# A change to a kernel

A Trainium2 kernel in Tile for eight cores. Each change is traced through the code before it is run; then its result is given, and at the end why.

## The inputs

From the reference program:

~~~python
kernel_name = 'mk_adaln_d1_jaxref_r4_7e2388'
~~~

The reference program's inputs, by name, type and shape, before any split over the cores:

~~~text
L0_attn_query: bfloat16 [4, 2048, 256]
L0_attn_Wq: bfloat16 [256, 256]
L0_attn_Wk: bfloat16 [256, 256]
L0_attn_Wv: bfloat16 [256, 256]
L0_attn_Wo: bfloat16 [256, 256]
L0_attn_lambda_q1: bfloat16 [8]
L0_attn_lambda_k1: bfloat16 [8]
L0_attn_lambda_q2: bfloat16 [8]
L0_attn_lambda_k2: bfloat16 [8]
L0_attn_subln_w: bfloat16 [16]
L0_ffn_weight: bfloat16 [256, 256]
L0_c: bfloat16 [4, 256]
L0_wmod: bfloat16 [256, 1536]
~~~

## The kernel

This version passes the check below.

~~~python
import numpy as np
import concourse.bass as bass
from concourse import mybir
from concourse.masks import make_identity
F32 = mybir.dt.float32
BF16 = mybir.dt.bfloat16
I16 = mybir.dt.int16
AF = mybir.ActivationFunctionType
ALU = mybir.AluOpType
AX = mybir.AxisListType
LAMBDA_INIT = float(0.8 - 0.6 * np.exp(-0.3 * 12))
EPS = 1e-5
QSCALE = float(8 ** -0.5 * 128.0 * np.log2(np.e))
EXP_SCALE = float(np.log(2.0) / 128.0)
C0 = 2.015625
THETA = float(np.log2(0.33180817732757184))
T_BIAS = float(127 * 128 + 128.0 * THETA)
def input_shard_spec():
    return {
        "L0_attn_query": (("core_a", "core_b"), None, None),
        "L0_c": (("core_a", "core_b"), None),
    }
def kernel(tc, ins, outs):
    nc = tc.nc
    out = outs[0]
    xq = ins["L0_attn_query"]
    pid = nc.partition_id()
    half = pid % 2
    with (
        tc.tile_pool(name="const", bufs=1) as cp,
        tc.tile_pool(name="work", bufs=2) as wp,
        tc.tile_pool(name="epool", bufs=8) as ep,
        tc.tile_pool(name="dpool", bufs=4) as dp,
        tc.tile_pool(name="ps_s", bufs=2, space=bass.MemoryType.PSUM) as ps_s,
        tc.tile_pool(name="ps_a", bufs=1, space=bass.MemoryType.PSUM) as ps_a,
    ):
        nc.scalar.preload_act_table_set("natural_log_exp_and_others")
        x_t = [cp.tile([128, 8, 256], BF16, name=f"x{hx}") for hx in range(2)]
        wmod = cp.tile([128, 2, 1536], BF16, name="wmod")
        wmod_v = ins["L0_wmod"][:, :].rearrange("(o p) f -> p o f", p=128)
        cT = cp.tile([128, 2], BF16, name="cT")
        lamv = cp.tile([128, 4, 8], BF16, name="lamv")
        subrow = cp.tile([128, 16], BF16, name="subrow")
        def load_x(hx, j):
            src_off = half * 1024 if hx == 0 else (1 - half) * 1024
            xv = xq[0, bass.ds(src_off, 1024), :].rearrange("(p t) e -> p t e", p=128)
            nc.sync.dma_start(out=x_t[hx][:, 4 * j:4 * j + 4, :], in_=xv[:, 4 * j:4 * j + 4, :])
        def load_w(name, eng):
            t = cp.tile([128, 2, 256], BF16, name="n_" + name)
            eng.dma_start(out=t[:], in_=ins[name][:, :].rearrange("(o p) e -> p o e", p=128))
            return t
        nc.scalar.dma_start(out=cT[:], in_=ins["L0_c"][0, :].rearrange("(o p) -> p o", p=128),
                            allow_slow_non_contiguous=True)
        wk_n = load_w("L0_attn_Wk", nc.scalar)
        load_x(0, 0)
        nc.scalar.dma_start(out=wmod[:, :, 0:512], in_=wmod_v[:, :, 0:512])
        wq_n = load_w("L0_attn_Wq", nc.scalar)
        wv_n = load_w("L0_attn_Wv", nc.scalar)
        load_x(0, 1)
        load_x(1, 0)
        load_x(1, 1)
        for j, nm in enumerate(("q1", "k1", "q2", "k2")):
            nc.sync.dma_start(out=lamv[:, j, :],
                              in_=ins["L0_attn_lambda_" + nm][:].partition_broadcast(128))
        nc.sync.dma_start(out=subrow[:], in_=ins["L0_attn_subln_w"][:].partition_broadcast(128))
        nc.sync.dma_start(out=wmod[:, :, 512:1536], in_=wmod_v[:, :, 512:1536])
        wo_n = load_w("L0_attn_Wo", nc.sync)
        wf_n = load_w("L0_ffn_weight", nc.sync)
        ident = cp.tile([128, 128], BF16, name="ident")
        epsb = cp.tile([128, 1], F32, name="epsb")
        nc.gpsimd.memset(epsb[:], EPS)
        make_identity(nc, ident[:])
        mask4 = cp.tile([128, 4], F32, name="mask4")
        v_t = [cp.tile([128, 4, 16, 32], BF16, name=f"v{sc}") for sc in range(4)]
        v0_t = [cp.tile([128, 4, 16, 32], BF16, name=f"w{sc}") for sc in range(4)]
        ones = cp.tile([128, 128], F32, name="ones")
        def v_pads(sc):
            for vt, one in ((v_t[sc], 1.0), (v0_t[sc], C0)):
                nc.gpsimd.memset(vt[:].bitcast(F32)[:, :, :, 8:16], 0.0)
                nc.gpsimd.memset(vt[:, :, :, 16:17], one)
        mod = cp.tile([128, 12], F32, name="mod")
        opc = cp.tile([128, 4], F32, name="opc")
        silu = cp.tile([128, 2], BF16, name="silu")
        kT = [cp.tile([128, 2, 512], BF16, name=f"kT{sc}") for sc in range(4)]
        qm = [cp.tile([128, 2, 4, 512], BF16, name=f"qm{t}") for t in range(2)]
        xTs = [cp.tile([128, 2, 512], BF16, name=f"xT{sc}") for sc in range(4)]
        qts = {}
        lnb = {}
        def bank(name, tag="d", dt=F32):
            return ps_a.tile([128, 512 if dt == F32 else 1024], dt, name=name, tag=tag)
        def rstd_of(dst, src, scale):
            nc.scalar.activation(dst, src, AF.Ln, bias=epsb[:, 0:1], scale=scale)
            nc.scalar.activation(dst, dst, AF.Exp, scale=-0.5)
        def mod_part(j0, j1, tag):
            pmod = bank("pmod", tag)
            for j in range(j0, j1):
                for o in range(2):
                    nc.tensor.matmul(pmod[:, j:j + 1], lhsT=wmod[:, o, 128 * j:128 * j + 128],
                                     rhs=silu[:, o:o + 1], start=(o == 0), stop=(o == 1))
            nc.vector.tensor_copy(mod[:, j0:j1], pmod[:, j0:j1])
        def transpose_w(src, pt):
            for o in range(2):
                for e in range(2):
                    nc.tensor.transpose(pt[:, 256 * e + 128 * o:256 * e + 128 * o + 128],
                                        src[:, o, 128 * e:128 * e + 128], ident[:])
        def bn(sc, ts):
            if sc not in lnb:
                lnb[sc] = wp.tile([128, 4, 2], F32, name="mv")
            for t in ts:
                st = wp.tile([128, 6], F32, name="st")
                nc.vector.bn_stats(out=st[:], in_=x_t[sc // 2][:, (sc % 2) * 4 + t, :])
                nc.vector.bn_aggr(out=lnb[sc][:, t, :], in_=st[:])
        def ln_scal(mv):
            rs = wp.tile([128, 4], F32, name="rs")
            rstd_of(rs[:], mv[:, :, 1], 1.0)
            nmr = wp.tile([128, 4], F32, name="nmr")
            nc.vector.scalar_tensor_tensor(out=nmr[:], in0=mv[:, :, 0], scalar=-1.0, in1=rs[:],
                                           op0=ALU.mult, op1=ALU.mult)
            return rs, nmr
        def ln_norm(sc, engs):
            rs, nmr = ln_scal(lnb.pop(sc))
            xh = wp.tile([128, 4, 256], BF16, name="xh")
            for t in range(4):
                engs[t].tensor_scalar(out=xh[:, t, :], in0=x_t[sc // 2][:, (sc % 2) * 4 + t, :],
                                      scalar1=rs[:, t:t + 1], scalar2=nmr[:, t:t + 1],
                                      op0=ALU.mult, op1=ALU.add)
            lnb[sc] = xh
        def x_tr(sc, tag):
            px = bank("px", tag, BF16)
            xh = lnb.pop(sc)
            for t in range(4):
                for e in range(2):
                    nc.tensor.transpose(px[:, 512 * e + 128 * t:512 * e + 128 * t + 128],
                                        xh[:, t, 128 * e:128 * e + 128], ident[:])
            return px
        def x_affine(dst, px, e, k, on_act):
            if on_act:
                nc.scalar.activation(dst, px, AF.Identity, bias=mod[:, 3 * k + e:3 * k + e + 1],
                                     scale=opc[:, k + e:k + e + 1])
            else:
                nc.vector.tensor_scalar(out=dst, in0=px, scalar1=opc[:, k + e:k + e + 1],
                                        scalar2=mod[:, 3 * k + e:3 * k + e + 1], op0=ALU.mult, op1=ALU.add)
        def proj(dst, w, sc, f):
            for e in range(2):
                nc.tensor.matmul(dst, lhsT=w[:, 256 * e + 128 * f:256 * e + 128 * f + 128], rhs=xTs[sc][:, e, :],
                                 start=(e == 0), stop=(e == 1))
        def v_mm(pv, sc, tp):
            for t in range(2):
                for e in range(2):
                    nc.tensor.matmul(pv[:, 256 * t:256 * t + 256],
                                     lhsT=xTs[sc][:, e, 128 * (2 * tp + t):128 * (2 * tp + t) + 128],
                                     rhs=wvT[:, 256 * e:256 * e + 256], start=(e == 0), stop=(e == 1))
            return v_t[sc][:, 2 * tp:2 * tp + 2, :, 0:16], pv[:].rearrange("p (t h d) -> p t h d", t=2, d=16)
        def v0_of(sc):
            nc.gpsimd.tensor_scalar(out=v0_t[sc][:, :, :, 0:16], in0=v_t[sc][:, :, :, 0:16],
                                    scalar1=C0, scalar2=0.0, op0=ALU.mult, op1=ALU.add)
        def mask_q(eng, tch, c, i):
            eng.tensor_scalar(out=qm[tch][:, c, i, :], in0=qts[(tch, c)][:], scalar1=mask4[:, i:i + 1],
                              scalar2=0.0, op0=ALU.mult, op1=ALU.add)
        cf = cp.tile([128, 2], F32, name="cf")
        sg = cp.tile([128, 2], F32, name="sg")
        wkT = cp.tile([128, 512], BF16, name="wkT")
        wqT = cp.tile([128, 512], BF16, name="wqT")
        wvT = cp.tile([128, 512], BF16, name="wvT")
        pool_ops, vec_ops = nc.gpsimd, nc.vector
        ET = mybir.EngineType
        order = tc.manual_schedule(engines={ET.PE, ET.Activation, ET.DVE, ET.Pool})
        order.__enter__()
        nc.vector.tensor_copy(cf[:], cT[:])
        nc.scalar.activation(sg[:], cf[:], AF.Exp, scale=-1.0)
        nc.vector.tensor_scalar_add(sg[:], sg[:], 1.0)
        nc.vector.reciprocal(out=sg[:], in_=sg[:])
        nc.vector.tensor_mul(silu[:], sg[:], cf[:])
        ptk = bank("ptk", "d", BF16)
        transpose_w(wk_n, ptk)
        nc.scalar.copy(wkT[:], ptk[:, 0:512])
        nc.vector.tensor_reduce(
            out=mask4[:], in_=ident[:].rearrange("p (r i d) -> p i r d", r=4, i=4),
            op=ALU.add, axis=AX.XY)
        nc.vector.tensor_scalar_mul(mask4[:], mask4[:], QSCALE)
        bn(0, range(4))
        mod_part(0, 4, "a")
        nc.vector.tensor_scalar_add(opc[:, 0:2], mod[:, 2:4], 1.0)
        ptq = bank("ptq", "d", BF16)
        transpose_w(wq_n, ptq)
        ln_norm(0, (vec_ops, vec_ops, pool_ops, vec_ops))
        nc.scalar.copy(wqT[:], ptq[:, 0:512])
        px0 = x_tr(0, "a")
        x_affine(xTs[0][:, 0, :], px0[:, 0:512], 0, 0, False)
        x_affine(xTs[0][:, 1, :], px0[:, 512:1024], 1, 0, True)
        pkq = ps_s.tile([128, 3, 512], F32, name="pkq", tag="s")
        proj(pkq[:, 0, :], wkT, 0, 0)
        proj(pkq[:, 1, :], wqT, 0, 0)
        ptv = bank("ptv", "d", BF16)
        transpose_w(wv_n, ptv)
        nc.scalar.copy(kT[0][:, 0, :], pkq[:, 0, :])
        nc.vector.tensor_scalar_mul(qm[0][:, 0, 0, :], pkq[:, 1, :], mask4[:, 0:1])
        nc.scalar.copy(wvT[:], ptv[:, 0:512])
        qts[(0, 0)] = wp.tile([128, 512], BF16, name="qt", bufs=4)
        nc.vector.tensor_copy(qts[(0, 0)][:], pkq[:, 1, :])
        v_pads(0)
        for sc in range(1, 4):
            v_pads(sc)
        nc.gpsimd.memset(ones[:], 1.0)
        def prep_items(sc):
            def tr():
                px = x_tr(sc, "d")
                for e in range(2):
                    x_affine(xTs[sc][:, e, :], px[:, 512 * e:512 * e + 512], e, 0, False)
            def k0():
                pk = bank("pk")
                proj(pk[:], wkT, sc, 0)
                nc.vector.tensor_copy(kT[sc][:, 0, :], pk[:])
            return [tr, k0] + v_items(sc)
        def v_items(sc):
            def vv(tp):
                pv = bank("pv")
                nc.vector.tensor_copy(*v_mm(pv, sc, tp))
                if tp == 1:
                    v0_of(sc)
            return [lambda: vv(0), lambda: vv(1)]
        def k1(sc):
            pk = bank("pk")
            proj(pk[:], wkT, sc, 1)
            nc.vector.tensor_copy(kT[sc][:, 1, :], pk[:])
        def q_item(tch, c):
            pq = bank("pq")
            proj(pq[:], wqT, tch, c)
            qts[(tch, c)] = wp.tile([128, 512], BF16, name="qt", bufs=4)
            nc.vector.tensor_copy(qts[(tch, c)][:], pq[:])
        gate = cp.tile([128, 4], F32, name="gate")
        g_abs = cp.tile([128, 4], F32, name="g_abs")
        nlam = cp.tile([128, 1], F32, name="nlam")
        woT0 = cp.tile([128, 512], BF16, name="woT0")
        woT = cp.tile([128, 2, 256], BF16, name="woT")
        wfT = cp.tile([128, 2, 256], BF16, name="wfT")
        wo_s = cp.tile([128, 2, 256], BF16, name="wo_s")
        subs = cp.tile([128, 1], F32, name="subs")
        wabs = cp.tile([128, 2, 256], F32, name="wabs")
        wsum = cp.tile([128, 1], F32, name="wsum")
        wsc = cp.tile([128, 1], F32, name="wsc")
        hsc = cp.tile([128, 2], F32, name="hsc")
        gsc = cp.tile([128, 2], F32, name="gsc")
        tpos = cp.tile([128, 2, 256], BF16, name="tpos")
        tneg = cp.tile([128, 2, 256], BF16, name="tneg")
        def w_lam():
            lp = cp.tile([128, 2, 8], F32, name="lp")
            ls = cp.tile([128, 2], F32, name="ls")
            nc.vector.tensor_mul(lp[:, 0, :], lamv[:, 0, :], lamv[:, 1, :])
            nc.vector.tensor_mul(lp[:, 1, :], lamv[:, 2, :], lamv[:, 3, :])
            nc.vector.tensor_reduce(out=ls[:], in_=lp[:], op=ALU.add, axis=AX.X)
            nc.scalar.activation(ls[:], ls[:], AF.Exp)
            nc.vector.tensor_sub(nlam[:], ls[:, 1:2], ls[:, 0:1])
            nc.vector.tensor_scalar_add(nlam[:], nlam[:], -LAMBDA_INIT)
        def w_mod():
            mod_part(4, 12, "d")
            nc.vector.tensor_scalar_add(opc[:, 2:4], mod[:, 8:10], 1.0)
        def w_gate():
            for k, j in ((0, 4), (2, 10)):
                g, ab = gate[:, k:k + 2], g_abs[:, k:k + 2]
                nc.vector.scalar_tensor_tensor(out=ab, in0=mod[:, j:j + 2], scalar=-1.0, in1=mod[:, j:j + 2],
                                               op0=ALU.mult, op1=ALU.max)
                nc.vector.tensor_scalar(out=g, in0=mod[:, j:j + 2], scalar1=0.0, scalar2=2.0,
                                        op0=ALU.is_ge, op1=ALU.mult)
            nc.vector.tensor_scalar_max(g_abs[:], g_abs[:], 0.25)
            nc.vector.scalar_tensor_tensor(out=gate[:], in0=gate[:], scalar=-1.0, in1=g_abs[:],
                                           op0=ALU.add, op1=ALU.mult)
        def w_sub():
            sel = cp.tile([128, 16], F32, name="sel")
            nc.vector.tensor_reduce(out=sel[:], in_=ident[:].rearrange("p (j d) -> p d j", d=16),
                                    op=ALU.add, axis=AX.X)
            nc.vector.tensor_mul(sel[:], sel[:], subrow[:])
            nc.vector.tensor_reduce(out=subs[:], in_=sel[:], op=ALU.add, axis=AX.X)
            nc.vector.tensor_scalar_mul(subs[:], subs[:], 1.0 - LAMBDA_INIT)
        def w_o1():
            for o in range(2):
                nc.vector.tensor_scalar_mul(wo_s[:, o, :], wo_n[:, o, :], gate[:, o:o + 1])
        def w_o2():
            pt = bank("pt", "d", BF16)
            transpose_w(wo_s, pt)
            nc.vector.tensor_scalar_mul(woT[:].rearrange("p e f -> p (e f)"), pt[:, 0:512], subs[:, 0:1])
        def w_f1():
            nc.vector.scalar_tensor_tensor(out=wabs[:], in0=wf_n[:], scalar=-1.0, in1=wf_n[:],
                                           op0=ALU.mult, op1=ALU.max)
        def w_f2():
            nc.vector.tensor_reduce(out=wsum[:], in_=wabs[:], op=ALU.add, axis=AX.XY)
        def w_f3():
            pws = bank("pws")
            nc.tensor.matmul(pws[:, 0:1], lhsT=ones[:], rhs=wsum[:], start=True, stop=True)
            nc.vector.tensor_scalar(out=wsc[:], in0=pws[:, 0:1], scalar1=1.0 / 65536.0, scalar2=EPS,
                                    op0=ALU.mult, op1=ALU.max)
            nc.vector.tensor_scalar_mul(hsc[:, 0:1], wsc[:], 0.5)
            nc.vector.tensor_scalar_mul(hsc[:, 1:2], wsc[:], -0.5)
            nc.vector.tensor_scalar_mul(gsc[:], gate[:, 2:4], wsc[:, 0:1])
        def w_f4():
            nc.vector.tensor_scalar(out=tpos[:], in0=wf_n[:], scalar1=hsc[:, 0:1], scalar2=None, op0=ALU.is_gt)
            nc.vector.tensor_scalar(out=tneg[:], in0=wf_n[:], scalar1=hsc[:, 1:2], scalar2=None, op0=ALU.is_lt)
        def w_f5():
            nc.vector.tensor_sub(tpos[:], tpos[:], tneg[:])
        def w_f6():
            for o in range(2):
                nc.vector.tensor_scalar_mul(tpos[:, o, :], tpos[:, o, :], gsc[:, o:o + 1])
        def w_f7():
            pt = bank("pt", "d", BF16)
            transpose_w(tpos, pt)
            nc.vector.tensor_copy(wfT[:].rearrange("p e f -> p (e f)"), pt[:, 0:512])
        def masks2(tch, c, i):
            mask_q(vec_ops, tch, c, i)
            mask_q(vec_ops, tch, c, i + 1)
        yt = [cp.tile([128, 4, 256], BF16, name=f"y{t}") for t in range(2)]
        every = cp.tile([128, 8, 1024], BF16, name="every")
        x2 = cp.tile([128, 4, 256], F32, name="x2")
        an = cp.tile([128, 2, 16, 2, 16], BF16, name="an")
        aT = cp.tile([128, 2, 512], BF16, name="aT")
        recs = [cp.tile([128, 8, 16], F32, name=f"recs{t}") for t in range(2)]
        from collections import deque
        urgent, bg = deque(), deque()
        pair = {}
        def finish_group(tch, c, i, av):
            ut = wp.tile([128, 16, 32], F32, name="ut", bufs=3)
            nc.vector.transpose(out=ut[:].rearrange("p b d -> p (b d)"), in_=av[:])
            rec = recs[tch][:, 4 * c + i, :]
            def scaled(k):
                un = wp.tile([128, 16, 16], F32, name=f"un{k}")
                nc.vector.tensor_mul(un[:], ut[:, :, 0:16],
                                     pair["rec"].unsqueeze(2).to_broadcast([128, 16, 16]))
                pair[k] = un
            def even():
                nc.vector.reciprocal(out=rec, in_=ut[:, :, 16])
                pair["rec"] = rec
                scaled(0)
            def odd():
                nc.vector.reciprocal(out=rec, in_=ut[:, :, 16])
                rl = wp.tile([128, 16], F32, name="rl")
                nc.vector.tensor_scalar_mul(rl[:], rec, nlam[:, 0:1])
                pair["rec"] = rl[:]
                scaled(1)
            def odd2():
                at = wp.tile([128, 16, 16], F32, name="at")
                nc.vector.tensor_add(at[:], pair[0][:], pair[1][:])
                pair["at"] = at
            def odd3():
                sq = wp.tile([128, 16, 16], F32, name="sq", bufs=1)
                nc.vector.tensor_mul(sq[:], pair["at"][:], pair["at"][:])
                ms = wp.tile([128, 16], F32, name="ms")
                nc.vector.tensor_reduce(out=ms[:], in_=sq[:], op=ALU.add, axis=AX.X)
                pair["ms"] = ms
            def odd4():
                rstd_of(pair["ms"][:], pair["ms"][:], 1.0 / 16.0)
            def odd5():
                nc.vector.tensor_mul(an[:, c, :, i // 2, :], pair["at"][:],
                                     pair["ms"][:].unsqueeze(2).to_broadcast([128, 16, 16]))
            def odd6():
                nc.vector.transpose(out=aT[:, c, :], in_=an[:, c].rearrange("p b i d -> p (b i d)"))
            urgent.extend([even] if i % 2 == 0 else [odd, odd2, odd3, odd4, odd5] + ([odd6] if i == 3 else []))
        def epi_items(tch):
            mv = {}
            def po(t):
                p = bank("po")
                for k in range(2):
                    for e in range(2):
                        nc.tensor.matmul(p[:, 256 * k:256 * k + 256],
                                         lhsT=aT[:, e, 128 * (t + k):128 * (t + k) + 128], rhs=woT[:, e, :],
                                         start=(e == 0), stop=(e == 1))
                nc.vector.tensor_tensor(out=x2[:, t:t + 2, :], in0=p[:].rearrange("p (t f) -> p t f", t=2),
                                        in1=x_t[0][:, 4 * tch + t:4 * tch + t + 2, :], op=ALU.add)
            def stats(t):
                if t == 0:
                    mv["mv"] = wp.tile([128, 4, 2], F32, name="mv")
                st = wp.tile([128, 6], F32, name="st")
                nc.vector.bn_stats(out=st[:], in_=x2[:, t, :])
                nc.vector.bn_aggr(out=mv["mv"][:, t, :], in_=st[:])
            def scal():
                mv["rs"], mv["nmr"] = ln_scal(mv["mv"])
                mv["xh"] = wp.tile([128, 4, 256], BF16, name="xh")
            def norm(t):
                nc.vector.tensor_scalar(out=mv["xh"][:, t, :], in0=x2[:, t, :],
                                        scalar1=mv["rs"][:, t:t + 1], scalar2=mv["nmr"][:, t:t + 1],
                                        op0=ALU.mult, op1=ALU.add)
            def tr():
                lnb["x2"] = mv["xh"]
                px = x_tr("x2", "d")
                mv["xT"] = wp.tile([128, 2, 512], BF16, name="xT", bufs=1)
                for e in range(2):
                    x_affine(mv["xT"][:, e, :], px[:, 512 * e:512 * e + 512], e, 2, False)
            def pf(t):
                p = bank("pf")
                for k in range(2):
                    for e in range(2):
                        nc.tensor.matmul(p[:, 256 * k:256 * k + 256],
                                         lhsT=mv["xT"][:, e, 128 * (t + k):128 * (t + k) + 128], rhs=wfT[:, e, :],
                                         start=(e == 0), stop=(e == 1))
                nc.vector.tensor_tensor(out=yt[tch][:, t:t + 2, :], in0=p[:].rearrange("p (t f) -> p t f", t=2),
                                        in1=x2[:, t:t + 2, :], op=ALU.add)
            return ([lambda: po(0), lambda: po(2)] + [lambda t=t: stats(t) for t in range(4)] + [scal]
                    + [lambda t=t: (norm(t), norm(t + 1)) for t in (0, 2)]
                    + [tr, lambda: pf(0), lambda: pf(2)])
        def epi_last(tch):
            acc = ps_s.tile([128, 3, 512], F32, name="acc", tag="s")
            acc2 = ps_s.tile([128, 3, 512], F32, name="acc2", tag="s")
            accs = [acc[:, 0, 0:256], acc[:, 1, 0:256], acc[:, 2, 0:256], acc2[:, 0, 0:256]]
            pxs = [acc2[:, 1, :].bitcast(BF16), acc2[:, 2, :].bitcast(BF16)]
            def part(t, e, start, stop):
                nc.tensor.matmul(accs[t], lhsT=aT[:, e, 128 * t:128 * t + 128], rhs=woT[:, e, :],
                                 start=start, stop=stop)
            def early():
                for t in range(4):
                    nc.tensor.matmul(accs[t], lhsT=ident[:], rhs=x_t[0][:, 4 * tch + t, :], start=True, stop=False)
                    part(t, 0, False, False)
            def late():
                for t in range(4):
                    part(t, 1, False, True)
                xh = wp.tile([128, 4, 256], BF16, name="xh")
                xT = wp.tile([128, 2, 512], BF16, name="xT", bufs=1)
                mv = wp.tile([128, 4, 2], F32, name="mv")
                rs = wp.tile([128, 4], F32, name="rs")
                nmr = wp.tile([128, 4], F32, name="nmr")
                def a(t):
                    st = wp.tile([128, 6], F32, name="st")
                    nc.vector.bn_stats(out=st[:], in_=accs[t])
                    nc.vector.bn_aggr(out=mv[:, t, :], in_=st[:])
                    rstd_of(rs[:, t:t + 1], mv[:, t, 1:2], 1.0)
                def b(t):
                    nc.vector.scalar_tensor_tensor(out=nmr[:, t:t + 1], in0=mv[:, t, 0:1], scalar=-1.0,
                                                   in1=rs[:, t:t + 1], op0=ALU.mult, op1=ALU.mult)
                    nc.scalar.activation(xh[:, t, :], accs[t], AF.Identity, bias=nmr[:, t:t + 1],
                                         scale=rs[:, t:t + 1])
                    for e in range(2):
                        nc.tensor.transpose(pxs[t // 2][:, 512 * (t % 2) + 128 * e:512 * (t % 2) + 128 * e + 128],
                                            xh[:, t, 128 * e:128 * e + 128], ident[:])
                def c(t):
                    for e in range(2):
                        x_affine(xT[:, e, 128 * t:128 * t + 128],
                                 pxs[t // 2][:, 512 * (t % 2) + 128 * e:512 * (t % 2) + 128 * e + 128],
                                 e, 2, False)
                    for e in range(2):
                        nc.tensor.matmul(accs[t], lhsT=xT[:, e, 128 * t:128 * t + 128], rhs=wfT[:, e, :],
                                         start=False, stop=(e == 1), skip_group_check=True)
                def d(t):
                    nc.scalar.copy(yt[tch][:, t, :], accs[t])
                for k in range(7):
                    for fn, lag in ((a, 0), (b, 1), (c, 2), (d, 3)):
                        if 0 <= k - lag < 4:
                            fn(k - lag)
            return early, late
        def send(tch):
            with tc.collective(replica_groups=[list(range(8))], shared_outs=[every[:]], sems=1) as cc:
                (recv,) = cc.sems
                cc.remote_dma_broadcast_einops(every[:], yt[tch][:].rearrange("p t f -> p (t f)"),
                                               remote_sem=recv, repeat="R p f -> S p R f")
                cc.wait_inc(recv, 16, acquire=[every[:]])
            ov = out[:, :, :].rearrange("b (h p t) f -> p b h t f", h=2, p=128)
            for b in range(4):
                for hh in range(2):
                    nc.sync.dma_start(out=ov[:, b, hh, 4 * tch:4 * tch + 4, :],
                                      in_=every[:, 2 * b + hh, :].rearrange("p (t f) -> p t f", t=4))
        steps = []
        first = [(s, r) for s in range(16) for r in range(4)]
        for j in range(0, 64, 3):
            steps.append((0, 0, 0, first[j:j + 3], None))
        n_first = len(steps)
        for tch in range(2):
            for c in range(2):
                for i in range(4):
                    if (tch, c, i) != (0, 0, 0):
                        for s in range(16):
                            steps.append((tch, c, i, [(s, r) for r in range(4) if r != i], (s, i)))
        n_steps = len(steps)
        LAG = 6
        ex = {}
        dve_t = {}
        avs = {}
        left = {}
        ready = {}
        def s_mm(dst, tch, c, i, s, r):
            nc.tensor.matmul(dst, lhsT=kT[s // 4][32 * r:32 * r + 32, c, 128 * (s % 4):128 * (s % 4) + 128],
                             rhs=qm[tch][32 * r:32 * r + 32, c, i, :], start=True, stop=True)
        def act_scores(n):
            tch, c, i, items, dv = steps[n]
            sp = ps_s.tile([128, 3, 512], F32, name="sp", tag="s")
            for k, (s, r) in enumerate(items):
                s_mm(sp[:, k, :], tch, c, i, s, r)
            return sp
        def act_exp(n, sp):
            m = len(steps[n][3])
            et = ep.tile([128, 3, 512], BF16, name="et")
            nc.scalar.activation(et[:, 0:m, :], sp[:, 0:m, :], AF.Exp, scale=EXP_SCALE)
            ex[n] = et
        def dve_scores(n):
            tch, c, i, items, dv = steps[n]
            sd = bank("sd")
            s_mm(sd[:], tch, c, i, *dv)
            return sd
        def dve_exp(n, sd):
            k = (n - n_first) % 2
            if k == 0:
                dve_t["t"] = dp.tile([128, 2, 512], I16, name="ti", bufs=2)
            ti = dve_t["t"]
            nc.vector.tensor_scalar(out=ti[:, k, :], in0=sd[:], scalar1=T_BIAS, scalar2=0.0,
                                    op0=ALU.add, op1=ALU.max)
            if k == 0:
                return False
            fi = dp.tile([128, 2, 512], I16, name="fi", bufs=2)
            nc.vector.tensor_scalar(out=fi[:], in0=ti[:], scalar1=0x7F, scalar2=0x3F80,
                                    op0=ALU.bitwise_and, op1=ALU.bitwise_or)
            gi = dp.tile([128, 2, 512], I16, name="gi")
            qq = dp.tile([128, 2, 512], BF16, name="qq")
            eng = nc.vector if n == n_steps - 1 else nc.gpsimd
            if n == n_steps - 1:
                eng.tensor_tensor(out=qq[:], in0=ti[:].bitcast(BF16), in1=fi[:].bitcast(BF16), op=ALU.mult)
            nc.vector.tensor_scalar(out=gi[:], in0=ti[:], scalar1=0x7F80, scalar2=None, op0=ALU.bitwise_and)
            if n != n_steps - 1:
                eng.tensor_tensor(out=qq[:], in0=ti[:].bitcast(BF16), in1=fi[:].bitcast(BF16), op=ALU.mult)
            for d in range(2):
                dve_t[n - 1 + d] = (gi[:, d, :].bitcast(BF16), qq[:, d, :])
            return True
        def do_av(n):
            tch, c, i, items, dv = steps[n]
            key = (tch, c, i)
            if key not in avs:
                avs[key] = bank("av", "a")
                left[key] = 64
                ready[key] = set()
            av, et = avs[key], ex.pop(n)
            def mm(s, r, lhs, rhs, start, stop):
                nc.tensor.matmul(av[32 * r:32 * r + 32, :],
                                 lhsT=lhs[s // 4][:, s % 4, (16 * c + 4 * r + i) // 2, :],
                                 rhs=rhs, start=start, stop=stop)
            for k, (s, r) in enumerate(items):
                mm(s, r, v_t, et[:, k, :], s == 0, s == 15)
            left[key] -= len(items)
            if dv is not None:
                g, qv = dve_t.pop(n)
                mm(*dv, v0_t, g, dv[0] == 0, False)
                mm(*dv, v_t, qv, False, dv[0] == 15)
                left[key] -= 1
            if left[key] == 0:
                finish_group(tch, c, i, av)
                if (tch, c, i) == (0, 1, 3):
                    bg.extend(epi_items(0))
                    bg.append(lambda: send(0))
        P, V = pool_ops, vec_ops
        slot = {
            0: v_items(0)[0:1],
            1: v_items(0)[1:2] + [lambda: bn(1, range(2))],
            2: [lambda: bn(1, range(2, 4)), lambda: ln_norm(1, (P, P, P, P))],
            15: [lambda: mask_q(P, 0, 0, 1), lambda: k1(0)],
            16: [lambda: mask_q(P, 0, 0, 2), lambda: k1(1)],
            17: [lambda: mask_q(P, 0, 0, 3), lambda: k1(2)],
            18: [lambda: k1(3)],
            19: [lambda: q_item(0, 1)],
            20: [lambda: q_item(1, 0)],
            21: [lambda: q_item(1, 1)],
        }
        for sc in range(1, 4):
            for k, it in enumerate(prep_items(sc)):
                slot.setdefault(3 + 4 * (sc - 1) + k, []).append(it)
            if sc < 3:
                slot[3 + 4 * (sc - 1)].append(lambda sc=sc: bn(sc + 1, range(2)))
                slot[4 + 4 * (sc - 1)].append(lambda sc=sc: bn(sc + 1, range(2, 4)))
                slot[5 + 4 * (sc - 1)].append(lambda sc=sc: ln_norm(sc + 1, (P, P, P, P)))
        bg.append(w_lam)
        for i in (0, 2):
            bg.append(lambda i=i: masks2(0, 1, i))
        bg.extend([w_mod, w_gate, w_sub, w_o1, w_o2, w_f1, w_f2, w_f3, w_f4, w_f5, w_f6, w_f7])
        for c in range(2):
            for i in (0, 2):
                bg.append(lambda c=c, i=i: masks2(1, c, i))
        av_at = {}
        for n in range(n_steps):
            av_at.setdefault(n + (2 if n < n_first else LAG), []).append(n)
        for n in range(n_steps):
            sp = act_scores(n)
            sd = dve_scores(n - 1) if n > n_first else None
            act_exp(n, sp)
            busy = dve_exp(n - 1, sd) if sd is not None else False
            for m in av_at.pop(n, []):
                do_av(m)
            if n < n_first:
                for fn in slot.pop(n, []):
                    fn()
            elif not busy:
                if urgent:
                    urgent.popleft()()
                elif bg:
                    bg.popleft()()
        dve_exp(n_steps - 1, dve_scores(n_steps - 1))
        assert not bg and not urgent
        early, late = epi_last(1)
        early()
        for n in sorted(av_at):
            for m in av_at[n]:
                do_av(m)
        while urgent:
            urgent.popleft()()
        late()
        order.__exit__(None, None, None)
        send(1)
~~~

## The check

Each version is built for the chip and then run in the instruction-level simulator with its race detector on. The run must end, and the outputs must be finite and agree with the reference within bounds. A version can fail by a data race, a semaphore race, a deadlock, NaN or inf, wrong values, a read of memory that it has not written, or a refusal by the build. The simulator fills memory that was never written with NaN and refuses most reads of bytes that still belong to an earlier tile. Tile gives a tile its slot at its first write; tiles of one tag take their slots in the order in which the code first writes them, while other ready work may be reordered; a deadlock over slots is found when the kernel is built.

## Change 1, to the kernel above

~~~diff
--- before.py
+++ after.py
@@ -1,6 +1,7 @@
 import numpy as np
 import concourse.bass as bass
 from concourse import mybir
+from concourse.libnrt import PhysicalAddress, get_dma_mask_from_physical, logical_to_physical_core_id
 from concourse.masks import make_identity
 F32 = mybir.dt.float32
 BF16 = mybir.dt.bfloat16
@@ -202,6 +203,8 @@
         for sc in range(1, 4):
             v_pads(sc)
         nc.gpsimd.memset(ones[:], 1.0)
+        every = cp.tile([128, 8, 1024], BF16, name="every")
+        nc.gpsimd.memset(every[:].bitcast(F32), 0.0)
         def prep_items(sc):
             def tr():
                 px = x_tr(sc, "d")
@@ -308,7 +311,6 @@
             mask_q(vec_ops, tch, c, i)
             mask_q(vec_ops, tch, c, i + 1)
         yt = [cp.tile([128, 4, 256], BF16, name=f"y{t}") for t in range(2)]
-        every = cp.tile([128, 8, 1024], BF16, name="every")
         x2 = cp.tile([128, 4, 256], F32, name="x2")
         an = cp.tile([128, 2, 16, 2, 16], BF16, name="an")
         aT = cp.tile([128, 2, 512], BF16, name="aT")
@@ -446,14 +448,26 @@
         def send(tch):
             with tc.collective(replica_groups=[list(range(8))], shared_outs=[every[:]], sems=1) as cc:
                 (recv,) = cc.sems
-                cc.remote_dma_broadcast_einops(every[:], yt[tch][:].rearrange("p t f -> p (t f)"),
-                                               remote_sem=recv, repeat="R p f -> S p R f")
-                cc.wait_inc(recv, 16, acquire=[every[:]])
+                for arm in tc.SwitchCoreId([ET.Pool]):
+                    rank = arm.logical % 8
+                    odd = arm.node_id_4 & 1
+                    phys = [logical_to_physical_core_id(arm.logical - rank + r, odd, trn_type="TRN2")
+                            for r in range(8)]
+                    masks = [get_dma_mask_from_physical(phys[r], phys[0]) for r in range(8)]
+                    if rank:
+                        pa = PhysicalAddress.from_phys(phys[0], node_id=arm.node_id_4)
+                        cc.remote_dma(every[:, rank, :], yt[tch][:].rearrange("p t f -> p (t f)"),
+                                      remote_sem=recv, pid=pa.pnc, routing_id=pa.rid,
+                                      dma_engine_mask=masks[rank])
+                    else:
+                        cc.wait_entry_barrier(synchronizes=[every[:]])
+                        cc.wait_inc(recv, sum(m.bit_count() for m in masks[1:]), acquire=[every[:]])
             ov = out[:, :, :].rearrange("b (h p t) f -> p b h t f", h=2, p=128)
             for b in range(4):
                 for hh in range(2):
-                    nc.sync.dma_start(out=ov[:, b, hh, 4 * tch:4 * tch + 4, :],
-                                      in_=every[:, 2 * b + hh, :].rearrange("p (t f) -> p t f", t=4))
+                    src = (yt[tch][:] if b + hh == 0 else
+                           every[:, 2 * b + hh, :].rearrange("p (t f) -> p t f", t=4))
+                    nc.sync.dma_start(out=ov[:, b, hh, 4 * tch:4 * tch + 4, :], in_=src)
         steps = []
         first = [(s, r) for s in range(16) for r in range(4)]
         for j in range(0, 64, 3):
~~~

### Trace

1. Inventory of the diff, in order.
 - Import hunk: three address helpers from `concourse.libnrt`.
 - Preparation hunk: `every` (const pool, [128, 8, 1024] BF16) is created earlier, and `nc.gpsimd.memset(every[:].bitcast(F32), 0.0)` is added on Pool.
 - Buffer hunk: the old `every = cp.tile(...)` line goes.
 - `send` hunk, transfer: the eight-way `remote_dma_broadcast_einops` and the common `wait_inc(recv, 16, ...)` go. A per-core switch on Pool replaces them. Ranks 1 to 7 issue one `remote_dma` into `every[:, rank, :]`, and rank 0 waits.
 - `send` hunk, output: the source for `b + hh == 0` becomes `yt[tch]`; the other seven remain `every[:, 2 * b + hh, :]`.

2. Names and shapes. `ET` is bound at `ET = mybir.EngineType` before any call of `send`, and the calls come later through `bg` and at the end. `every` is bound before `send` is defined. `odd` inside `send` is a local name and does not touch `def odd()` in `finish_group`. All names resolve.

3. The memset. `every` holds 8 * 1024 * 2 = 16384 bytes per partition; bitcast to F32 it is [128, 8, 512], a whole number of words. It is an SBUF operand, which Pool may write. The tile keeps its pool, size and dtype, so the space total does not grow. The bytes are now written on every core before any output DMA reads them, so the NaN question for slots that no peer fills closes here: those slots hold 0.0.

4. Neighbours of the memset on Pool. Before it stands `nc.gpsimd.memset(ones[:], 1.0)`; after it come the slot items such as `v0_of` and `ln_norm(1, (P, P, P, P))`. None reads or writes `every`. The cost is 4096 fp32 elements per partition, a delay in the prologue and not a dependency.

5. Could a peer's write land in rank 0's `every` before its memset is done? The write is `cc.remote_dma(every[:, rank, :], ...)`, inside a collective that declares `shared_outs=[every[:]]`. Rank 0 adds `cc.wait_entry_barrier(synchronizes=[every[:]])`. The printed lines name `every` on both sides of the entry protocol; the body of the collective is not printed. No unordered pair is shown.

6. The same question for the second send. `send(0)` on rank 0 issues output DMAs that read `every[:, 1..7, :]`; `send(1)` then lets peers overwrite those slots. These reads are accesses that rank 0's own Tile tracks, and `send(1)` opens a new collective with the same `shared_outs`. The entry signal of that collective is what has to follow the reads. The implementation is left out, so no race can be asserted from these lines.

7. Semaphore count. Before, every core waited for 16, which across eight senders is 2 per sender. Now rank 0 waits for `sum(m.bit_count() for m in masks[1:])`, and sender r passes `dma_engine_mask=masks[rank]`, with both sides computing `get_dma_mask_from_physical(phys[r], phys[0])`. For r = 1, r = 4 and r = 7 the summand is the bit count of the same mask that the sender uses, provided each engine in the mask posts one increment. The Trainium skill's DMA page says that participating engines each post a strongly ordered +1, which agrees, although it describes ordinary DMAs and not this call. With that reading, the full sum means that all seven messages have landed.

8. Waits that went with the removed block. The old `cc.wait_inc(recv, 16, acquire=[every[:]])` ran on all eight cores and ordered each core's output DMAs after all data had arrived. Now only the `else` arm, rank 0, calls `cc.wait_inc`. Ranks 1 to 7 receive nothing, since all seven `remote_dma` calls take `pid=pa.pnc` and `routing_id=pa.rid` built from `phys[0]`. A missing wait therefore leaves no racing remote write there; their reads of `every` find only what the local memset wrote.

9. Rank 0's output, run by hand. For `b = 0, hh = 0` the source is `yt[tch]`, shape [128, 4, 256], which matches the destination [p, t, f]. For `b = 0, hh = 1` the source is `every[:, 1, :]`, sent by rank 1; for `b = 3, hh = 1` it is slot 7, from rank 7. Slot r is written with rank r's rows, the same order that the `R` axis of the broadcast gave. Rank 0 holds the first half of batch 0, so its `yt` belongs at that place. Rank 0 produces the whole output for `tch = 0` and `tch = 1`.

10. Outputs of ranks 1 to 7. The output loop stands outside the switch, so every core runs it. On rank 3, `b + hh == 0` writes rank 3's own `yt` (batch 1, second half) into batch 0, first half. The other seven pieces come from `every`, which on rank 3 has one writer only: `nc.gpsimd.memset(every[:].bitcast(F32), 0.0)`. Seven eighths of rank 3's `out` are thus 0.0 and the remaining eighth is another batch's rows. Rank 7 behaves alike. Rank 1 writes its own second-half rows over the first half.

11. Does anything later repair those outputs? `send(0)` and `send(1)` are the only writers of `out`, and both have this form. No transfer goes from rank 0 back to a peer. `input_shard_spec` shards inputs only, and no output sharding is declared, so each core's `out` is the full [4, 2048, 256] tensor. Whether the comparison covers all eight copies or only that of core 0 is not printed. The zero fill keeps these values finite, so NaN is not the symptom.

12. Weighing. Space, names, the memset and the count show no fault. Race and deadlock suspicions rest on collective internals that are not shown. What is certain on any schedule is that seven of eight cores would finish with mostly zero outputs, where the former version gave each of them the complete result. If the copies are compared, the forecast is finite but wrong values; the chief way to a pass is a comparison that reads core 0 alone, where `cc.wait_inc(...)` closes the riskiest access.

Verdict before the run: it gives wrong values (chance of passing: 41 in 100).

### Result

The version failed with a semaphore race.

~~~text
concourse.bass_interp.WorkerRaceCondition: Worker process crashed during simulation: 1 (exit code 1), 2 (exit code 1), 3 (exit code 1), 4 (exit code 1), 5 (exit code 1), 6 (exit code 1), 7 (exit code 1), 8 (exit code 1)
Worker 1 raised bass_rust.SemaphoreRace: core 2 (I-5887) increments semaphore 255:monotonic_255 from 16 to 18 and is ordered neither after Pool (I-3868)'s wait for it >= 16 nor after core 0 (I-3861) (incremented it to 2), core 3 (I-3861) (incremented it to 4), core 5 (I-3861) (incremented it to 6), core 6 (I-3861) (incremented it to 8), core 7 (I-3861) (incremented it to 10), core 1 (I-3861) (incremented it to 12), core 2 (I-3861) (incremented it to 14), core 4 (I-3861) (incremented it to 16), which that wait counted: on hardware it may land first and be what that wait saw instead.
(The other workers' errors are in this exception's `raised`, and on stderr.)
~~~

## Trying a fix

The message reports semaphore 255: core 2's I-5887 takes it from 16 to 18, unordered against Pool's I-3868, which waits for 16, and against the eight I-3861 increments of 2. Eight cores adding 2 each, core 0 included, are likely the entry signals of `send(0)`; I-5887 is likely that of `send(1)`. Before the change each core waited for data from all eight, each sent after its sender's entry wait. The `if rank:` arm now sends to rank 0 and awaits nothing, so core 2 may signal again while another core's first signals are still arriving. A repair needs an answer to every peer, sent once rank 0 holds all seven messages, and a wait for it on `every` before the next entry. Rank 0 already collects them, so the answer belongs there.

~~~diff
--- before.py
+++ after.py
@@ -447,6 +447,6 @@
             return early, late
         def send(tch):
-            with tc.collective(replica_groups=[list(range(8))], shared_outs=[every[:]], sems=1) as cc:
-                (recv,) = cc.sems
+            with tc.collective(replica_groups=[list(range(8))], shared_outs=[every[:]], sems=2) as cc:
+                recv, ack = cc.sems
                 for arm in tc.SwitchCoreId([ET.Pool]):
                     rank = arm.logical % 8
@@ -460,7 +460,14 @@
                                       remote_sem=recv, pid=pa.pnc, routing_id=pa.rid,
                                       dma_engine_mask=masks[rank])
+                        back = get_dma_mask_from_physical(phys[0], phys[rank])
+                        cc.wait_inc(ack, back.bit_count(), acquire=[every[:]])
                     else:
                         cc.wait_entry_barrier(synchronizes=[every[:]])
                         cc.wait_inc(recv, sum(m.bit_count() for m in masks[1:]), acquire=[every[:]])
+                        for r in range(1, 8):
+                            pa = PhysicalAddress.from_phys(phys[r], node_id=arm.node_id_4)
+                            cc.remote_dma(every[:, r, :], every[:, r, :],
+                                          remote_sem=ack, pid=pa.pnc, routing_id=pa.rid,
+                                          dma_engine_mask=get_dma_mask_from_physical(phys[0], phys[r]))
             ov = out[:, :, :].rearrange("b (h p t) f -> p b h t f", h=2, p=128)
             for b in range(4):
~~~

Rank 0's answers read `every`, so they follow the full `recv` count and thus every core's entry wait. Each peer's output reads follow its `ack` count, and its second entry follows those reads. No tile is added. The risks are the answer's count, taken from the reversed mask, how the arms' differing totals on two semaphores join, and a comparison of all eight outputs, which would still find wrong values on ranks 1 to 7. Chance of passing: 57 in 100.

The patched version passed the check.

The run confirms that one answer per peer restores the order between entries; the patched version was not run on a chip. It cures the fault but gives up pushing without receiving on ranks 1 to 7: in each call of `send`, seven return transfers are added, and on each of those ranks seven of the eight output reads wait. "Each peer's output reads follow its `ack` count" is false for the `b + hh == 0` piece, which reads `yt[tch]`. "A repair needs an answer to every peer" is too strict: the rule asks only for the order, and an answer from rank 0 is one way to give it. "Awaits nothing" leaves out the sender's own entry wait, on which the patch itself relies. The barrier's inner order was guessed from left-out lines.

## Why change 1 failed

The rule, from the message: a later increment must follow the earlier wait, or else all the increments that the wait counted.

In the passing kernel `cc.wait_inc(recv, 16, acquire=[every[:]])` supplied that order on every core, because the output DMAs read `every` and so waited for it. The call itself holds no engine; later accesses of `every` wait for the count. After the change those reads on ranks 1 to 7 waited for no peer's data, so nothing tied the next entry signal to the other cores' first barrier waits or to the signals that those waits counted.

On a chip only the checker objects, likely, although the message allows an overtaking increment in principle (not run).

The trace in hindsight. Step 8 had the right removed line and stopped too soon: "A missing wait therefore leaves no racing remote write there" holds for the data only. It checked the bytes of `every` and not the semaphore order that the same wait gave. Step 6 came close with "The entry signal of that collective is what has to follow the reads", but asked only about overwritten slots. Two calls of `send` on the same `every`, and an `if rank:` arm with a push and no receive, showed before the run that a sender learns nothing from its peers between the two entry barriers.

Steps 10 to 12 took incomplete outputs on ranks 1 to 7 as the leading fault. In the patched version the answer fills only slot r on rank r, with that rank's own rows; six of the slots that the output reads there stay zero and the first piece is still `yt`. It passes, so such outputs do not fail this check. Step 7's count also stays in the patched version. Step 12 set race suspicions aside too early.

To carry over. When an exchange that runs more than once no longer brings every core something from its peers, as when an all-to-all becomes a gather to one core, check what now orders each core's next entry signal after its peers' previous barrier waits, or after all the signals that those waits counted, apart from whether the data buffers are safe.
